# A change to a kernel

A Trainium2 kernel in raw Bass. Each change is traced through the code before it is run; then its result is given, and at the end why.

## The inputs

From the reference program:

~~~python
kernel_name = 'mk_hybrid_d1_jaxref_r4_32e7fc'
~~~

The reference program's inputs, by name, type and shape:

~~~text
L0_attn_a_x: float32 [4, 512, 512]
L0_attn_a_w_in: float32 [6144, 512]
L0_attn_a_w_out: float32 [512, 2048]
L0_attn_b_Wqa: float32 [512, 384]
L0_attn_b_Wqb: float32 [384, 2048]
L0_attn_b_Wkva: float32 [512, 192]
L0_attn_b_Wkvb: float32 [128, 3072]
L0_attn_b_Wo: float32 [2048, 512]
L0_ffn_gate_w: float32 [512, 8]
L0_ffn_w1: float32 [8, 512, 256]
L0_ffn_b1: float32 [8, 256]
L0_ffn_w2: float32 [8, 256, 512]
L0_ffn_b2: float32 [8, 512]
L0_ffn_shared_w1: float32 [512, 512]
L0_ffn_shared_b1: float32 [512]
L0_ffn_shared_w2: float32 [512, 512]
L0_ffn_shared_b2: float32 [512]
~~~

## The kernel

This version passes the check below. Parts that the changes do not touch are left out, as marked.

~~~python
from contextlib import ExitStack
import numpy as np
import concourse.bass as bass
from concourse import mybir
F32 = mybir.dt.float32
F32R = mybir.dt.float32r
BF16 = mybir.dt.bfloat16
I32 = mybir.dt.int32
U32 = mybir.dt.uint32
ALU = mybir.AluOpType
ACT = mybir.ActivationFunctionType
AX = mybir.AxisListType
P = 128
D = 512
KD = D // P
B = 4
S = 512
NT = S // P
# ... lines 19 to 23 left out
E = 8
# ... lines 25 to 27 left out
TILES = B * S * 2 // P + E - 1
# ... lines 29 to 31 left out
STARTS = [0, 2 * NT, 3 * NT, TOKENS]
GROUPS = len(STARTS) - 1
GT = 2 * NT
WCOLS = 2 * (1024 + 1024)
SLOT = WCOLS + 264
HF = 256
# ... lines 38 to 88 left out
def norm_stats_vector(nc, dve, m, n, r, b, tile_loaded=None):
    c = B * r + b
    for t in range(NT):
        if tile_loaded:
            dve.wait_ge(tile_loaded[t], 16)
        nc.vector.bn_stats(m.stats[:, b, t, :], m.x[:, b * NT + t, :]).then_inc(n.stats_done, 1)
    for t in range(NT):
        dve.wait_ge(n.stats_done, c * NT + t + 1)
        nc.vector.bn_aggr(m.moments[:, b, t, :], m.stats[:, b, t, :]).then_inc(n.moments_done, 1)
# ... lines 98 to 101 left out
    nc.vector.reciprocal(m.rstd0[:, b, :], m.root[:, b, :]).then_inc(n.newton, 1)
# ... lines 103 to 107 left out
    nc.vector.tensor_scalar(factor, product_, -0.5, 1.5, ALU.mult, ALU.add).then_inc(n.newton, 1)
# ... lines 109 to 127 left out
def norm_root_scalar(nc, act, m, n, r, b):
    act.wait_ge(n.var_done, B * r + b + 1)
    nc.scalar.activation(m.root[:, b, :], m.var[:, b, :], ACT.Sqrt).then_inc(n.root_done, 1)
# ... lines 131 to 144 left out
OPEN = -1
def nothing(*_):
# ... lines 147 to 179 left out
def attend_tensor(nc, pe, m, a, mla, input_ready, first=nothing, after=nothing):
# ... lines 181 to 213 left out
    def output(v, slot, tiles):
        if tiles[0] == 0:
            pe.wait_ge(a.o_lo, v + 1)
        for t in tiles:
            ge(pe, a.y_added, NT * v + t - 1)
            at = slice(t * P, t * P + P)
            product(nc, m.bank[6 + t % 2][:, :], m.o[HI][:, at], m.o[LO][:, at],
                    m.wo[HI][:, slot, :], m.wo[LO][:, slot, :], True, True).then_inc(a.y_done, 1)
# ... lines 222 to 324 left out
def split_weights(nc, act, m, a, mla, h, part, again, free=nothing):
# ... lines 326 to 335 left out
    if mla and part == 2:
# ... lines 337 to 339 left out
        nc.scalar.activation(m.w[HI][:, dst[0]:dst[1]], m.wo_raw[:, 0:D], ACT.Copy).then_inc(a.w_hi, 1)
    else:
        nc.scalar.activation(m.w[HI][:, dst[0]:dst[1]], m.w_raw[:, src[0]:src[1]], ACT.Copy).then_inc(a.w_hi, 1)
def attend_scalar(nc, act, m, a, mla, free, first=nothing, mid=nothing, after=nothing, prepare=nothing):
# ... lines 344 to 346 left out
    def split_wo(h, odd, again):
        act.wait_ge(a.wo_loaded, 16 * h + 16)
        if again:
            act.wait_ge(a.y_done, 16 * h - 8)
# ... lines 351 to 370 left out
    def step(h, odd, b, n1, new=True, mid=None, hook=nothing):
# ... lines 372 to 398 left out
        if new:
            act.wait_ge(a.proj_done, proj * s + 2)
            if mla:
                nc.scalar.activation(m.xT[HI][0:HALF, b, KQ, :], m.bank[4][0:HALF, :], ACT.Copy).then_inc(a.k_hi, 1)
                if b == 0:
                    act.wait_ge(a.combined, h + 1)
                    if n1:
                        act.wait_ge(a.y_done, 16 * h - 8)
# ... lines 407 to 450 left out
def attend_vector(nc, dve, m, a, mla, first=nothing, mid=nothing, after=nothing):
    proj = a.projections
    def mask_and_max(u, b):
        for t in range(NT):
            out, _ = scores_of(m, t)
            n = (t + 1) * P
            nc.vector.tensor_tensor_reduce(
                out=m.s[:, S_AT[t]:S_AT[t] + n], in0=out[:, 0:n], in1=m.mask[:, S - n:S], scale=-SCALE,
                scalar=FLT_MAX, op0=ALU.add, op1=ALU.min, accum_out=m.top[:, b, t:t + 1]).then_inc(a.masked, 1)
    def add_output(v, b, tiles):
        for t in tiles:
            dve.wait_ge(a.y_done, NT * v + t + 1)
            xt = m.x[:, b * NT + t, :]
            nc.vector.scalar_tensor_tensor(out=xt, in0=m.bank[6 + t % 2][:, :], scalar=m.inv[:, b, t:t + 1],
                                           in1=xt, op0=ALU.mult, op1=ALU.add).then_inc(a.y_added, 1)
# ... lines 466 to 543 left out
def attend_gpsimd(nc, pool, m, a, mla, prepare=nothing):
# ... lines 545 to 556 left out
    def head(h, odd):
# ... lines 558 to 568 left out
        for b in range(B):
# ... lines 570 to 575 left out
            nc.gpsimd.tensor_tensor(m.qf[HALF:P, :], m.ra[HALF:P, :], m.rb[HALF:P, :],
                                    ALU.add).then_inc(a.rope_added, 1)
# ... lines 578 to 591 left out
def load_head(sp, m, a, w_dram, wo_dram, h):
    sp.dma_start(m.w_raw[:, 0:w_dram.shape[2]], w_dram[one(h), :, :].rearrange("h p n -> p (h n)")).then_inc(a.w_loaded, 16)
    sp.dma_start(m.wo_raw[:, 0:D], wo_dram[one(h), :, :].rearrange("h p n -> p (h n)")).then_inc(a.wo_loaded, 16)
def load_values(sp, m, a, wv_dram, pair):
    sp.dma_start(m.vw_raw, wv_dram[one(pair), :, :].rearrange("h p (a n) -> p (h a) n", a=2)).then_inc(a.vw_loaded, 16)
def attend_sync(nc, sp, m, a, mla, w_dram, wo_dram, wv_dram=None, prepare=nothing, after=nothing):
# ... lines 598 to 646 left out
def prepare_gpsimd(nc, pool, m, small):
    def prepare(h, odd, part):
        pool.wait_ge(m.prep_hi, twice_piece(h, odd, part) + 2)
        nc.gpsimd.tensor_tensor(m.raw_lo, m.raw, m.prep_hi_t.bitcast(F32), ALU.subtract).then_inc(m.prep_lo, 2)
        if isinstance(h, int) and h == 0 and part == 1:
# ... lines 652 to 659 left out
            nc.gpsimd.tensor_tensor(m.b2raw, m.b2raw, m.b2both, ALU.add).then_inc(m.b1_split, 1)
# ... lines 661 to 675 left out
def latent_tensor(nc, pe, m, l, f, input_ready, first):
    for b in range(B):
        input_ready(b)
        for c in range(KQ + 2):
            if b == 0 and c == 0:
                pe.wait_ge(l.w_in, 32 * 4)
            if b == 0 and c == KQ - 1:
                pe.wait_ge(f.y_added, NT * B * SHARED)
            if b:
                if c <= KQ:
                    pe.wait_ge(l.lo, (KQ + 1) * (b - 1) + c + 1)
                else:
                    pe.wait_ge(l.rope_out, b)
            for k in range(KD):
                at = slice(k * 384 + c * P, k * 384 + c * P + P) if c < KQ else \
                    slice(k * 192 + HALF * (c - KQ), k * 192 + HALF * (c - KQ) + P)
                w = m.w if c < KQ else m.wo1
                last = product(nc, m.bank[LATENT_BANK[c]][:, :], w[HI][:, at], w[LO][:, at],
                               m.xT[HI][:, b, k, :], m.xT[LO][:, b, k, :], k == 0, k == KD - 1)
            last.then_inc(l.done, 1)
            if c:
                first(b, c - 1)
        pe.wait_ge(l.ckv_out, b + 1)
        ge(pe, l.tok_out, b)
# ... lines 700 to 706 stand in the diff
        act.wait_ge(l.done, (KQ + 2) * b + KQ + 1)
        nc.scalar.activation(m.ckv32[:, :], m.bank[5][:, :], ACT.Copy).then_inc(l.ckv_out, 1)
        first(b, NT - 1)
        act.wait_ge(l.done, (KQ + 2) * (b + 1))
        if b == B - 1:
            then()
        for c in range(KQ + 1):
            out = m.xT[HI][:, b, c, :] if c < KQ else m.ckv[HI][:, b, :]
            nc.scalar.activation(out, m.bank[LATENT_BANK[c]][:, :], ACT.Copy).then_inc(l.hi, 1)
        act.wait_ge(l.tok_done, b + 1)
        if b == 0:
            act.wait_ge(rt.combined, 4 * NT)
# ... lines 719 to 725 stand in the diff
            dve.wait_ge(m.rope_loaded, 32)
        ge(dve, l.rope_added, b)
        rotate(nc, m, m.bank[6]).then_inc(l.rope_out, 1)
    for b in range(B):
        for i in range(OPEN, NT):
            first(b, i)
        if b == B - 1:
            rotary(b)
        for c in range(KQ + 1):
# ... lines 735 to 748 stand in the diff
            combined()
        pool.wait_ge(l.rope_out, b + 1)
        if b:
            pool.wait_ge(l.rope_lo, b)
        if b == B - 1:
            pool.wait_ge(a.w_lo, 3)
        nc.gpsimd.tensor_tensor(m.qf[HALF:P, :], m.ra[HALF:P, :], m.rb[HALF:P, :], ALU.add).then_inc(l.rope_added, 1)
        pool.wait_ge(l.rope_hi, b + 1)
        nc.gpsimd.tensor_tensor(m.xT[LO][HALF:P, b, KQ, :], m.qf[HALF:P, :],
                                m.xT[HI][HALF:P, b, KQ, :].bitcast(F32), ALU.subtract).then_inc(l.rope_lo, 1)
    pool.wait_ge(l.rope_lo, B)
READ = 2
# ... lines 761 to 763 left out
CHAIN = 20
def wide(x, n=E):
    return x.rearrange("p (n a) -> p n a", a=1).to_broadcast([P, x.shape[1], n])
def across(x, n):
    return x.rearrange("p (a e) -> p a e", a=1).to_broadcast([P, n, x.shape[1]])
def group(q):
    return STARTS[q + 1] - STARTS[q], slice(STARTS[q], STARTS[q + 1])
def chained(dve, sem, count):
    def then(op):
# ... lines 773 to 775 left out
    return then
def turned_logits(m, b):
    bank, at = (7, 256) if b < 2 else (4, 0)
    at += (b % 2) * NT * 2 * E
    return m.bank[bank][:, at:at + NT * 2 * E]
def pick_vector(nc, dve, m, g, L, q):
    count = [CHAIN * (GROUPS * L + q)]
    then = chained(dve, g.chain, count)
    n, at = group(q)
    logits, pick1, pick2 = (t[:, 0:n, :] for t in (m.logits, m.pick1, m.pick2))
    def first_of_largest(top, pick, rank):
        then(nc.vector.tensor_reduce(top, logits, axis=AX.X, op=ALU.max))
        then(nc.vector.tensor_tensor(pick, logits, wide(top), ALU.is_equal))
        then(nc.vector.tensor_tensor(pick, pick, across(m.table[:, RAMP], n), ALU.mult))
        then(nc.vector.tensor_reduce(rank, pick, axis=AX.X, op=ALU.max))
        then(nc.vector.tensor_tensor(pick, pick, wide(rank), ALU.is_equal))
    dve.wait_ge(g.logits_done, B * L + STARTS[q + 1] // NT)
    bank, first = (7, 256) if q == 0 else (4, (q - 1) * NT * 2 * E)
    halves = m.bank[bank][:, first:first + n * 2 * E].rearrange("p (n e) -> p n e", e=2 * E)
    then(nc.vector.tensor_copy(pick1, halves[:, :, 0:E]))
    then(nc.vector.tensor_tensor(logits, pick1, halves[:, :, E:2 * E], ALU.add))
    assert count[0] == CHAIN * (GROUPS * L + q) + READ
    first_of_largest(m.top1[:, at], pick1, m.meta[:, at, 1])
    assert count[0] == CHAIN * (GROUPS * L + q) + RANKED + 1
    then(nc.vector.scalar_tensor_tensor(out=logits, in0=pick1, scalar=-FLT_MAX,
                                        in1=logits, op0=ALU.mult, op1=ALU.add))
    first_of_largest(m.top2[:, at], pick2, m.rank[:, 0:n])
    then(nc.vector.tensor_tensor(m.picked[q > 0][:, 0:n, :], pick1, pick2, ALU.add))
    assert count[0] == CHAIN * (GROUPS * L + q) + PICKED
def place_vector(nc, dve, m, g, L, q):
    count = [CHAIN * (GROUPS * L + q) + PICKED]
    then = chained(dve, g.chain, count)
    dve.wait_ge(g.rank_done, GROUPS * L + q + 1)
    n, at = group(q)
    logits, place = m.logits[:, 0:n, :], m.place[:, 0:n, :]
    base = m.base[:, q - 1, :] if q else m.table[:, REGION]
    ranks = m.bank[7][:, 0:n * E].rearrange("p (n e) -> p n e", e=E)
    then(nc.vector.tensor_tensor(place, ranks, across(base, n), ALU.add))
    then(nc.vector.tensor_tensor(m.base[:, q, :], m.bank[7][:, n * E:n * E + E], base, ALU.add))
# ... lines 815 to 819 left out
def gate_vector(nc, dve, m, g, L):
    count = [4 * L]
    then = chained(dve, g.gated, count)
# ... lines 823 to 830 left out
COUNT = slice(2 * E + 16, 2 * E + 16 + TILES)
# ... lines 832 to 835 left out
E_AT, R_AT, END_AT = 0, TILES, 2 * TILES
def tables_vector(nc, dve, m, rt, L):
    count = [TABLES * L]
    then = chained(dve, rt.tabled, count)
# ... lines 840 to 847 left out
    tiles = m.table[:, COUNT].rearrange("p (i a) -> p i a", a=1).to_broadcast([P, TILES, E - 1])
# ... lines 849 to 854 left out
    then(nc.vector.tensor_tensor(over[:, 1, :], m.table[:, COUNT], over[:, 1, :], ALU.subtract))
    then(nc.vector.scalar_tensor_tensor(out=over[:, 1, :], in0=over[:, 0, :], scalar=float(CAP // P),
                                        in1=over[:, 1, :], op0=ALU.mult, op1=ALU.add))
# ... lines 858 to 860 left out
    nc.vector.tensor_scalar(m.esc[:, :], over[:, 0, :], -1.0, float(E), ALU.mult, ALU.add).then_inc(rt.tables_out, 1)
# ... lines 862 to 876 left out
def ffn_tensor(nc, pe, m, n, f, g, rt, a, L, tail=nothing):
    r, s0 = 2 * L + 1, 2 * B * L
    i0 = TILES * L
    def up(v, b, j):
# ... lines 881 to 883 left out
        for k in range(KD):
# ... lines 885 to 888 left out
            at = slice(k * HF + j * P, k * HF + j * P + P)
            last = product(nc, m.bank[j][:, :], w[HI][:, at], w[LO][:, at],
                           m.xT[HI][:, b, k, :], m.xT[LO][:, b, k, :], k == 0, k == KD - 1)
        last.then_inc(f.up_done, 1)
    def down(v, tiles, placed=0):
        s = s0 + v
        if tiles[0] == 0:
            pe.wait_ge(f.h_lo, KH * (s + 1))
            if v == 0:
                pe.wait_ge(f.w2_in, 32 * (L + 1))
            if v == B:
                pe.wait_ge(f.w2b_in, 32 * (L + 1))
        w = m.wo if v < B else m.wob
        for t in tiles:
            if t == 3 and placed:
                pe.wait_ge(g.placed, GROUPS * L + placed)
            ge(pe, f.y_added, NT * s - NT + t + 1)
            for k in range(KH):
                at = slice(t * P, t * P + P)
                last = product(nc, m.bank[Y_BANK[t]][:, :], m.hq[HI][:, HQ_SLOT[v], k, at], m.hq[LO][:, HQ_SLOT[v], k, at],
                               w[HI][:, k, :], w[LO][:, k, :], k == 0, k == KH - 1)
            last.then_inc(f.y_done, 1)
    def norm_tile(b, t):
        norm_tile_tensor(nc, pe, m, n, r, b, t)
    def ready(b):
        pe.wait_ge(n.xt_lo, NT * (B * r + b + 1))
    def logits(b):
        ge(pe, g.lt_out, B * L + b)
        for k in range(KD):
            for part in (HI, LO):
                last = nc.tensor.matmul(m.bank[3][0:2 * E, :], m.gw[:, k, :], m.xT[part][:, b, k, :],
                                        start=k == 0 and part == HI, stop=k == KD - 1 and part == LO)
        last.then_inc(g.lt_done, 1)
    def turn_logits(b):
        pe.wait_ge(g.lt_out, B * L + b + 1)
        for t in range(NT):
            col = t * 2 * E
            last = nc.tensor.transpose(turned_logits(m, b)[:, col:col + 2 * E], m.lt[b % 2][:, t * P:t * P + P],
                                       m.ident[0:2 * E, 0:2 * E])
        last.then_inc(g.logits_done, 1)
    def rank(q):
        pe.wait_ge(g.chain, CHAIN * (GROUPS * L + q) + PICKED)
# ... lines 931 to 940 left out
    def turn(i):
        pe.wait_ge(rt.xs_loaded[i % RING], ring_count(RING, L, i))
        if i == 0:
            pe.wait_ge(g.placed, GROUPS * (L + 1))
        ge(pe, rt.xs_lo, i0 + i - 1)
# ... lines 946 to 949 left out
    def route_up(i, slot):
        pe.wait_ge(rt.xs_lo, i0 + i + 1)
        ge(pe, rt.gelu_done, i0 + i - 1)
        if i < 2:
            pe.wait_ge(f.gelu_done, KH * (s0 + B + 1))
        out = m.bank[i % 2][:, 0:HF]
        for k in range(KD):
            at, w = slice(k * P, k * P + P), slot[:, k * HF:k * HF + HF]
            wl = slot[:, 1024 + k * HF:1024 + k * HF + HF]
            product(nc, out, m.xsT[HI][i % 2][:, at], m.xsT[LO][i % 2][:, at], w, wl, k == 0, False)
        nc.tensor.matmul(out, m.ones[0:2, :], slot[0:2, WCOLS:WCOLS + HF], start=False, stop=True).then_inc(rt.up_done, 1)
    def shared_added(bank):
        pe.wait_ge(f.y_added, NT * (s0 + B) + Y_BANK.index(bank) + 1)
    def turn_hidden(i):
        pe.wait_ge(rt.gelu_done, i0 + i + 1)
        ge(pe, rt.h_lo, i0 + i - 1)
# ... lines 966 to 971 left out
    def route_down(i, slot):
        pe.wait_ge(rt.h_lo, i0 + i + 1)
        ge(pe, rt.y_out, i0 + i - 1)
        if i < 2:
            shared_added(OUT_BANK[i % 2])
        for k in range(KH):
            at = slice(k * P, k * P + P)
            w = slot[:, 2048 + k * D:2048 + k * D + D]
            wl = slot[:, 3072 + k * D:3072 + k * D + D]
            last = product(nc, m.bank[OUT_BANK[i % 2]][:, :], m.hT[HI][:, i % 2, at], m.hT[LO][:, i % 2, at],
                           w, wl, k == 0, k == KH - 1)
        last.then_inc(rt.y_done, 1)
    ready(1)
    pe.wait_ge(m.gw_split, 2)
    pe.wait_ge(m.count_set, COUNT_SET)
    logits(0)
# ... lines 988 to 990 left out
    logits(1)
# ... lines 992 to 1000 left out
    down(0, (0, 1))
    ready(2)
    logits(2)
    down(0, (2, 3), placed=1)
# ... lines 1005 to 1008 left out
    down(1, (0, 1))
    norm_tile(3, 2)
    norm_tile(3, 3)
    down(1, (2, 3))
    ready(3)
    logits(3)
# ... lines 1015 to 1019 left out
    pe.wait_ge(g.placed, GROUPS * L + 2)
    rank(2)
    up(3, 3, 1)
    down(2, (0, 1, 2, 3), placed=3)
    up(B, 0, 0)
    up(B, 0, 1)
    down(3, (0, 1, 2, 3))
    turn(0)
    turn(1)
    down(B, (0, 1))
    pe.wait_ge(rt.tables_out, TABLES_OUT * (L + 1))
# ... lines 1031 to 1037 stand in the diff
            turn(i + 2)
        if i:
            route_down(i - 1, before)
        else:
            down(B, (2, 3))
        turn_hidden(i)
        before = slot
# ... lines 1045 to 1048 left out
    up(B + 2, 2, 1)
    pe.wait_ge(rt.y_out, i0 + TILES)
    down(B + 1, (0, 1, 2, 3))
# ... lines 1052 to 1059 stand in the diff
    def hidden(v, j):
        s, slot = s0 + v, HQ_SLOT[v]
        act.wait_ge(f.up_done, KH * s + j + 1)
        ge(act, f.h_lo, KH * s - KH + j + 1)
        if v == B + 1 and j == 0:
            act.wait_ge(rt.h_turned, i0 + TILES)
# ... lines 1066 to 1068 left out
        if j == 0 and HQ_BEFORE[v] is not None:
            act.wait_ge(f.y_done, NT * (s0 + HQ_BEFORE[v] + 1))
# ... lines 1071 to 1076 left out
    def logits(b):
        act.wait_ge(g.lt_done, B * L + b + 1)
        ge(act, g.logits_done, B * L + b - 1)
        nc.scalar.activation(m.lt[b % 2], m.bank[3][0:2 * E, :], ACT.Copy).then_inc(g.lt_out, 1)
    def tag(q):
        act.wait_ge(g.chain, CHAIN * (GROUPS * L + q) + RANKED)
        n, at = group(q)
        first = STARTS[q] % GT
        nc.scalar.activation(m.rows[q > 0][:, first:first + n, D:ROW], m.meta[:, at, :], ACT.Copy).then_inc(g.tagged, 1)
    def input_hi(i):
        act.wait_ge(rt.turned, i0 + i + 1)
        ge(act, rt.up_done, i0 + i - 1)
        nc.scalar.activation(m.xsT[HI][i % 2], m.bank[T_BANK[i % 2]][:, :], ACT.Copy).then_inc(rt.xs_hi, 1)
    def load(i):
        act.wait_ge(rt.turned, i0 + i - RING + 1)
        act.wait_ge(rt.marked, 2 * (i0 + i - RING + 1))
        block = act.value_load(m.tab[0:1, R_AT + i:R_AT + i + 1], min_val=0, max_val=BLOCKS - 1)
        load_rows(act, m, rt, xs_d, i, block)
    def gelu(i):
        act.wait_ge(rt.up_done, i0 + i + 1)
        ge(act, rt.h_turned, i0 + i - 1)
        nc.scalar.activation(m.hs[:, i % 2, :], m.bank[i % 2][:, 0:HF], ACT.Gelu).then_inc(rt.gelu_done, 1)
    def hidden_hi(i):
        act.wait_ge(rt.h_turned, i0 + i + 1)
        ge(act, rt.y_done, i0 + i - 1)
        nc.scalar.activation(m.hT[HI][:, i % 2, :], m.bank[H_BANK[i % 2]][:, 0:HF], ACT.Copy).then_inc(rt.h_hi, 1)
    logits(0)
    norm_root_scalar(nc, act, m, n, r, 2)
    hidden(0, 0)
    logits(1)
# ... lines 1107 to 1109 left out
    act.wait_ge(a.y_done, NT * B * H)
# ... lines 1111 to 1115 left out
    norm_tile(2, 3)
    logits(2)
    norm_tile(3, 0)
# ... lines 1119 to 1126 stand in the diff
    hidden(3, 0)
    hidden(3, 1)
    hidden(B, 0)
    hidden(B, 1)
    act.wait_ge(f.h_lo, KH * (s0 + B + 1))
    act.wait_ge(f.y_done, NT * (s0 + B))
# ... lines 1133 to 1144 left out
            nc.scalar.activation(m.gap_exp[:, :], m.gap[:, :], ACT.Exp).then_inc(g.exp_done, 1)
        hidden_hi(i)
    for v in range(B + 1, 2 * B):
# ... lines 1148 to 1156 stand in the diff
    def rest(v, j):
        slot = HQ_SLOT[v]
        dve.wait_ge(f.h_hi, KH * (s0 + v) + j + 1)
        nc.vector.tensor_tensor(m.hq[LO][:, slot, j, :], m.hid[:, j, :], m.hq[HI][:, slot, j, :].bitcast(F32),
                                ALU.subtract).then_inc(f.h_lo, 1)
    def add(v, tiles=range(NT)):
        b = v % B
        if v < B and b < 2:
            dve.wait_ge(rt.restaged, GT * L + NT * (b + 1))
        for t in tiles:
            dve.wait_ge(f.y_done, NT * (s0 + v) + t + 1)
            xt = m.x[:, b * NT + t, :]
            nc.vector.tensor_tensor(xt, m.bank[Y_BANK[t]][:, :], xt, ALU.add).then_inc(f.y_added, 1)
    def norm_tile(b, t):
        norm_tile_vector(nc, dve, m, n, r, b, t)
    def input_lo(i):
        dve.wait_ge(rt.xs_hi, i0 + i + 1)
        nc.vector.tensor_tensor(m.xsT[LO][i % 2], m.bank[T_BANK[i % 2]][:, :], m.xsT[HI][i % 2].bitcast(F32),
                                ALU.subtract).then_inc(rt.xs_lo, 1)
    def mark(i):
        rows = m.xs[i % RING]
        nc.vector.tensor_scalar(m.first[:, i % 2:i % 2 + 1], rows[:, D + 1:D + 2], m.esc[:, i:i + 1], -float(B * S),
                                ALU.is_equal, ALU.mult).then_inc(rt.marked, 1)
        dve.wait_ge(rt.marked, 2 * (i0 + i) + 1)
        nc.vector.scalar_tensor_tensor(out=m.ids[:, i % IDS:i % IDS + 1], in0=m.first[:, i % 2:i % 2 + 1],
                                       scalar=rows[:, D:D + 1], in1=m.table[:, PADS.start + i:PADS.start + i + 1],
                                       op0=ALU.add, op1=ALU.min).then_inc(rt.marked, 1)
    def hidden_lo(i):
        dve.wait_ge(rt.h_hi, i0 + i + 1)
        nc.vector.tensor_tensor(m.hT[LO][:, i % 2, :], m.bank[H_BANK[i % 2]][:, 0:HF],
                                m.hT[HI][:, i % 2, :].bitcast(F32), ALU.subtract).then_inc(rt.h_lo, 1)
    def output(i):
        expert = dve.value_load(m.tab[0:1, E_AT + i:E_AT + i + 1], min_val=0, max_val=E - 1)
        dve.wait_ge(rt.y_done, i0 + i + 1)
        if i >= Y_RING:
            dve.wait_ge(rt.y_stored[i % Y_RING], ring_count(Y_RING, L, i - Y_RING))
        nc.vector.tensor_tensor(m.yb[i % Y_RING], m.bank[OUT_BANK[i % 2]][:, :],
                                m.b2[:, bass.ds(expert % 2, 1), :].rearrange("p a n -> p (a n)"),
                                ALU.add).then_inc(rt.y_out, 1)
# ... lines 1196 to 1214 left out
    add(0)
    norm_tile(3, 0)
    norm_tile(3, 1)
    add(1, (0, 1))
# ... lines 1219 to 1221 left out
    add(1, (2, 3))
# ... lines 1223 to 1230 left out
    add(2)
    rest(B, 0)
    rest(B, 1)
    add(3)
# ... lines 1235 to 1239 left out
    add(B, (0, 1))
    for i in range(TILES):
# ... lines 1242 to 1246 left out
        else:
            add(B, (2, 3))
# ... lines 1249 to 1256 left out
    add(B + 1)
    combine_vector(nc, dve, m, rt, L, 0)
    rest(B + 3, 0)
    rest(B + 3, 1)
# ... lines 1261 to 1272 stand in the diff
    for t in range(NT):
        i = NT * b + t
        c = TOKENS * L + i
        xt = m.x[:, i, :]
        for k in range(2):
            if k:
                dve.wait_ge(rt.combined, 2 * c + 1)
            nc.vector.scalar_tensor_tensor(out=xt, in0=m.ys[L][b][k][t], scalar=m.g12[:, k, i:i + 1],
                                           in1=xt, op0=ALU.mult, op1=ALU.add).then_inc(rt.combined, 1)
    dve.wait_ge(rt.combined, 2 * (TOKENS * L + NT * (b + 1)))
def scale_scalar(nc, act, m, rt, g, L, b):
    act.wait_ge(g.gated, 4 * (L + 1))
    act.wait_ge(rt.ys_in[b], YS_LOADS[b] * (L + 1))
    for t in range(NT):
        i = NT * b + t
        for k in range(2):
            y = m.ys[L][b][k][t]
            nc.scalar.activation(y, y, ACT.Copy, scale=m.g12[:, k, i:i + 1]).then_inc(rt.scaled, 1)
def sum_gpsimd(nc, pool, m, rt, L, b):
    for t in range(NT):
        c = (TOKENS - NT) * L + NT * (b - 1) + t
        pool.wait_ge(rt.scaled, 2 * c + 2)
        first, second = (m.ys[L][b][k][t] for k in range(2))
        nc.gpsimd.tensor_tensor(first, first, second, ALU.add).then_inc(rt.summed, 1)
    pool.wait_ge(rt.summed, (TOKENS - NT) * L + NT * b)
def gather_vector(nc, dve, m, f, rt, L, b):
    dve.wait_ge(f.y_added, NT * (2 * B * L + B + b + 1))
    for t in range(NT):
        dve.wait_ge(rt.summed, (TOKENS - NT) * L + NT * (b - 1) + t + 1)
        xt = m.x[:, NT * b + t, :]
        nc.vector.tensor_tensor(xt, m.ys[L][b][0][t], xt, ALU.add).then_inc(rt.combined, 2)
    dve.wait_ge(rt.combined, 2 * (TOKENS * L + NT * (b + 1)))
YS_LOADS = [32, 32, 128, 32]
IDS = 8
def ffn_gpsimd(nc, pool, m, n, f, g, rt, a, L, xs_d, ys_d):
    r = 2 * L + 1
    i0 = TILES * L
    def restage(i):
# ... lines 1311 to 1313 left out
        nc.gpsimd.tensor_scalar(m.rows[0][:, i, 0:D], m.x[:, i, :], m.moments[:, b, t, 0:1], m.rstd[:, b, t:t + 1],
                                ALU.subtract, ALU.mult).then_inc(rt.restaged, 1)
    def scatter(i):
        if i in STARTS:
            q = STARTS.index(i)
            pool.wait_ge(g.placed, GROUPS * L + q + 1)
            pool.wait_ge(g.tagged, GROUPS * L + q + 1)
# ... lines 1321 to 1326 left out
    def scatter_out(i):
        pool.wait_ge(rt.marked, 2 * (i0 + i + 1))
        pool.wait_ge(rt.y_out, i0 + i + 1)
# ... lines 1330 to 1334 left out
    pool.wait_ge(m.filled, 32 * PIECES)
    for i in range(TOKENS):
# ... lines 1337 to 1343 stand in the diff
    eng.dma_start(m.xs[i % RING], rows).then_inc(rt.xs_loaded[i % RING], 16)
def load_split(sp, ws, piece, at, dst, sem):
    for part in (HI, LO):
        src = ws[piece, :, 1024 * part + at.start:1024 * part + at.stop]
        sp.dma_start(dst[part].bitcast(F32), src).then_inc(sem, 16)
# ... lines 1349 to 1360 stand in the diff
            for dst, tiles in m.ys_parts[L][b][k]:
                sp.dma_start(dst, rows[k, b, :, tiles, :]).then_inc(rt.ys_in[b], 16)
# ... lines 1363 to 1365 left out
    load_split(sp, ws, 2 * E + 3, whole, [t[:, :] for t in m.wob_flat], f.w2b_in)
    sp.wait_ge(a.proj_done, a.projections * B * H)
    load_split(sp, ws, 2 * E, whole, [t[:, 0:1024] for t in m.w], f.w1_in)
    sp.wait_ge(a.y_done, NT * B * H)
    load_split(sp, ws, 2 * E + 1, whole, m.wo1, f.w2_in)
    sp.wait_ge(a.av_done, B * H)
# ... lines 1372 to 1378 stand in the diff
    sp.wait_ge(rt.scattered[1], 32 * GT * (L + 1))
    for i in range(RING):
        if i == 2:
# ... lines 1382 to 1397 stand in the diff
        load_output(b)
    if L == 0:
        sp.wait_ge(f.up_done, KH * (s0 + 2 * B))
        after()
        sp.wait_ge(f.y_done, NT * (s0 + 2 * B))
# ... lines 1403 to 1414 left out
class AttendSems:
    def __init__(self, sem, mla):
# ... lines 1417 to 1439 left out
        self.y_done = sem("y_done")
# ... lines 1441 to 1453 left out
class LatentSems:
    def __init__(self, sem):
# ... lines 1456 to 1465 left out
        self.rope_lo = sem("rope_lo")
class GateSems:
    def __init__(self, sem):
# ... lines 1469 to 1471 left out
        self.chain = sem("chain")
# ... lines 1473 to 1477 left out
class RouteSems:
    def __init__(self, sem):
# ... lines 1480 to 1483 left out
        self.w_ready = sem("w_ready")
# ... lines 1485 to 1489 left out
        self.up_done = sem("up_done")
# ... lines 1491 to 1494 left out
        self.y_done = sem("y_done")
# ... lines 1496 to 1501 left out
class ExpertSems:
    def __init__(self, sem):
# ... lines 1504 to 1507 left out
        self.up_done = sem("up_done")
# ... lines 1509 to 1511 left out
        self.y_done = sem("y_done")
# ... lines 1513 to 1515 left out
def program(nc, x_in, wa, wva, woa, wb, wob, rope, gate, b1, wr, b1r, b2r, b2s, table, out):
    with ExitStack() as ctx:
        def sb(name, shape, dt=F32):
            return ctx.enter_context(nc.sbuf_tensor(name, shape, dt))
        places = {}
# ... lines 1521 to 1555 left out
        m.stats = sb("stats", [P, B, NT, 6])
        m.moments = sb("moments", [P, B, NT, 2])
        m.var, m.root, m.rstd0, m.rstd = (sb(n, [P, B, NT]) for n in ("var", "root", "rstd0", "rstd"))
        m.newt = sb("newt", [P, B, 3, NT])
        arena = rounded("arena", [P, 2 * SLOT])
        m.slots = arena[:, :].rearrange("p (s n) -> p s n", s=2)
# ... lines 1562 to 1574 left out
        m.b2 = sb("b2", [P, 2, D])
# ... lines 1576 to 1606 left out
        m.logits, m.pick1, m.pick2, m.place = (spare[0][:, 64 * i:64 * i + 64].rearrange("p (n e) -> p n e", e=E) for i in range(4))
# ... lines 1608 to 1616 left out
        m.esc, m.first, m.ids = sb("esc", [P, TILES]), sb("first", [P, 2]), sb("ids", [P, IDS], U32)
# ... lines 1618 to 1623 left out
        m.bank = [ctx.enter_context(nc.psum_tensor(f"bank{i}", [P, 512], F32)) for i in range(8)]
# ... lines 1625 to 1631 left out
        ws, bi, bs, ys_d = (nc.dram_tensor(n, shape, F32, kind="Internal").ap() for n, shape in (
# ... lines 1633 to 1635 left out
        a1, a2 = AttendSems(named("attn"), False), AttendSems(named("mla"), True)
        lat = LatentSems(named("latent"))
        g = GateSems(named("gate"))
        f, rt = ExpertSems(named("expert")), RouteSems(named("route"))
        block = ctx.enter_context(nc.Block())
        @block.sync
        def _(sp):
# ... lines 1643 to 1647 left out
            load_head(sp, m, a1, wa, woa, 0)
            load_values(sp, m, a1, wva, 0)
# ... lines 1650 to 1658 left out
            def store_biases():
                sp.wait_ge(m.b1_split, 3)
                sp.dma_start(bi[:, 0, :], m.b1hi.bitcast(F32)).then_inc(m.bias_stored, 16)
                sp.dma_start(bi[:, 1, :], m.b1lo.bitcast(F32)).then_inc(m.bias_stored, 16)
                sp.dma_start(bs, m.b2raw).then_inc(m.bias_stored, 16)
            def load_wkva():
                first = slice(512, 1024)
                load_split(sp, ws, 2 * E + 5, first, [t[:, 0:512] for t in m.wo1], lat.w_in)
                load_split(sp, ws, 2 * E + 6, slice(0, 256), [t[:, 512:768] for t in m.wo1], lat.w_in)
            def load_wqa():
                load_split(sp, ws, 2 * E + 4, slice(0, 1024), [t[:, 0:1024] for t in m.w], lat.w_in)
                load_split(sp, ws, 2 * E + 5, slice(0, 512), [t[:, 1024:1536] for t in m.w], lat.w_in)
            attend_sync(nc, sp, m, a1, False, wa, woa, wva, prepare_sync(sp, m, wr, ws, xs_d), store_biases)
            ffn_sync(nc, sp, m, n, f, g, rt, a1, 0, ws, bi, bs, xs_d[0], ys_d, load_wkva, load_wqa)
# ... lines 1673 to 1677 left out
            ffn_sync(nc, sp, m, n, f, g, rt, a2, 1, ws, bi, bs, xs_d[1], ys_d)
# ... lines 1679 to 1687 left out
        def _(pool):
# ... lines 1689 to 1692 left out
            nc.gpsimd.tensor_copy(m.blank[:, D:D + 2], m.table[:, PAD]).then_inc(m.zeros_set, 2)
            attend_gpsimd(nc, pool, m, a1, False, prepare_gpsimd(nc, pool, m, small_loaded))
            ffn_gpsimd(nc, pool, m, n, f, g, rt, a1, 0, xs_d[0], ys_d)
# ... lines 1696 to 1700 left out
            latent_gpsimd(nc, pool, m, lat, a2, lambda b: sum_gpsimd(nc, pool, m, rt, 0, b), lambda: [rest_weights(nc, pool, m, a2, True, 0, part) for part in range(3)],
# ... lines 1702 to 1704 left out
            pool.wait_ge(a2.v_lo, B * H)
            ffn_gpsimd(nc, pool, m, n, f, g, rt, a2, 1, xs_d[1], ys_d)
        places = {(1, i): (0, i) for i in range(NT)}
# ... lines 1708 to 1728 stand in the diff
        def _(act):
            def root(r):
                return lambda b: norm_root_scalar(nc, act, m, n, r, b)
# ... lines 1732 to 1748 stand in the diff
            ffn_scalar(nc, act, m, n, f, g, rt, a2, 1, xs_d[1])
        @block.vector
        def _(dve):
            def stats(r):
                def measured(b):
                    if r == 0 and b:
                        dve.wait_ge(x_loaded[b], 16)
                    norm_stats_vector(nc, dve, m, n, r, b, x0_loaded if r == b == 0 else None)
                return measured
            def start(r):
                return lambda b: norm_start_vector(nc, dve, m, n, r, b)
            def both(r):
                def begun(b):
                    stats(r)(b)
                    start(r)(b)
                return begun
# ... lines 1765 to 1784 stand in the diff
        @block.tensor
        def _(pe):
            def tile(r):
                return lambda b, t: norm_tile_tensor(nc, pe, m, n, r, b, t)
            def ready(r):
                return lambda b: pe.wait_ge(n.xt_lo, NT * (B * r + b + 1))
# ... lines 1791 to 1800 stand in the diff
                last = b if b == 0 else B - 1
                pe.wait_ge(lat.lo, (KQ + 1) * (last + 1))
                pe.wait_ge(lat.rope_lo, last + 1)
            def a1_banks():
                pe.wait_ge(a1.q_lo, B * H)
                pe.wait_ge(a1.k_lo, B * H)
            def a2_banks():
                pe.wait_ge(a2.nope_out, B * H)
                pe.wait_ge(a2.rope_out, B * H)
                pe.wait_ge(a2.k_lo, B * H)
# ... lines 1811 to 1819 stand in the diff
def kernel(**inputs):
    import concourse.bacc as bacc
# ... lines 1822 to 1824 left out
    def tiles(w, cols):
        return w.reshape(-1, P, cols).transpose(1, 0, 2)
# ... lines 1827 to 1830 left out
    wo_a = arr("L0_attn_a_w_out").T.reshape(H, DH, D)
# ... lines 1832 to 1837 left out
    wob = arr("L0_attn_b_Wo").reshape(H, DH, D)
    sw1, sb1, sw2 = arr("L0_ffn_shared_w1"), arr("L0_ffn_shared_b1"), arr("L0_ffn_shared_w2")
    def up_rows(w):
        return w.reshape(-1, KD, P, HF).transpose(0, 2, 1, 3).reshape(-1, P, KD * HF)
    def down_rows(w):
        return w.reshape(-1, KH, P, D).transpose(0, 2, 1, 3).reshape(-1, P, KH * D)
    b1 = sb1.reshape(SHARED, KH, P).transpose(2, 0, 1)
    shared = np.stack([up_rows(sw1.reshape(D, 2, HF).transpose(1, 0, 2)), down_rows(sw2.reshape(2, HF, D))], axis=1).reshape(2 * SHARED, P, 1024)
    experts = np.stack([up_rows(arr("L0_ffn_w1")), down_rows(arr("L0_ffn_w2"))], axis=1).reshape(2 * E, P, 1024)
    latent = np.concatenate([tiles(arr("L0_attn_b_Wqa"), 384).reshape(P, -1), tiles(wkva, 192).reshape(P, -1),
                             np.zeros((P, 1792), np.float32)], axis=1)
    wr = np.concatenate([experts, shared, latent.reshape(P, 4, 1024).transpose(1, 0, 2)])
    b2s = np.broadcast_to(arr("L0_ffn_shared_b2"), (E, D))
# ... lines 1851 to 1858 left out
    arrays = {
        "x_in": c(arr("L0_attn_a_x")), "wa": c(wqk), "wva": c(wv), "woa": c(wo_a),
        "wb": c(wb), "wob": c(wob), "rope": c(rope), "gate": c(tiles(arr("L0_ffn_gate_w"), E)),
# ... lines 1862 to 1865 left out
    args = [nc.dram_tensor("dram_" + k, v.shape, mybir.dt.from_np(v.dtype), kind="ExternalInput").ap() for k, v in arrays.items()]
    args.append(nc.dram_tensor("dram_out", (B, S, D), F32, kind="ExternalOutput").ap())
    program(nc, *args)
    r = run_bass_kernel_spmd(nc, [{"dram_" + k: v for k, v in arrays.items()}], core_ids=[0])
    return r.results[0]["dram_out"]
~~~

## The check

Each version is built for the chip and then run in the instruction-level simulator with its race detector on. The run must end, and the outputs must be finite and agree with the reference within bounds. A version can fail by a data race, a semaphore race, a deadlock, NaN or inf, wrong values, a read of memory that it has not written, or a refusal by the build. The simulator fills memory that was never written with NaN and refuses most reads of bytes that still belong to an earlier tile. The race detector takes semaphore waits and drains, with what follows from them, as order. Queue order serves between TensorE's matmuls and transposes, except in the row-tile case below; on another engine it does not order a compute instruction's write after an earlier compute instruction's read, whatever the distance. It also counts as data races, when nothing orders them, two engines on one PSUM bank and 32-partition quadrant, reads included; two matmuls from different row tiles of one tiling mode into one bank and quadrant; and two Pool instructions in which different Q7 cores both read or both write the same 16 partitions, the cores being counted from each operand's start partition. A wait on an engine's compute instruction covers its earlier compute instructions. Most reads of SBUF or PSUM bytes last written under another tensor's name are refused, padding included.

## Change 1, to the kernel above

~~~diff
--- before.py
+++ after.py
@@ -700,7 +700,7 @@
         for t in range(NT):
             last = nc.tensor.transpose(m.bank[7][:, t * P:t * P + P], m.ckv32[:, t * P:t * P + P], m.ident[:, :])
         last.then_inc(l.tok_done, 1)
-def latent_scalar(nc, act, m, l, rt, first, then):
+def latent_scalar(nc, act, m, l, rt, first, scale, then):
     for b in range(B):
         for i in range(OPEN, NT - 1):
             first(b, i)
@@ -719,7 +719,9 @@
         nc.scalar.activation(m.ctok[:, b, :], m.bank[7][:, :], ACT.Copy).then_inc(l.tok_out, 1)
         act.wait_ge(l.rope_added, b + 1)
         nc.scalar.activation(m.xT[HI][HALF:P, b, KQ, :], m.qf[HALF:P, :], ACT.Copy).then_inc(l.rope_hi, 1)
-def latent_vector(nc, dve, m, l, first):
+        if b == 0:
+            scale()
+def latent_vector(nc, dve, m, l, first, begin):
     def rotary(b):
         dve.wait_ge(l.done, (KQ + 2) * (b + 1))
         if b == 0:
@@ -735,14 +737,15 @@
             dve.wait_ge(l.hi, (KQ + 1) * b + c + 1)
             lo, hi = (m.xT[LO][:, b, c, :], m.xT[HI][:, b, c, :]) if c < KQ else (m.ckv[LO][:, b, :], m.ckv[HI][:, b, :])
             nc.vector.tensor_tensor(lo, m.bank[LATENT_BANK[c]][:, :], hi.bitcast(F32), ALU.subtract).then_inc(l.lo, 1)
+        if b + 2 < B:
+            begin(b + 2)
         if b < B - 1:
             rotary(b)
 def latent_gpsimd(nc, pool, m, l, a, sum_up, then, combined):
     for b in range(B):
-        if b + 2 < B:
-            if b:
-                pool.wait_ge(l.rope_lo, b)
-            sum_up(b + 2)
+        if b == 1:
+            pool.wait_ge(l.rope_lo, b)
+            sum_up(B - 1)
         if b == B - 1:
             pool.wait_ge(l.rope_lo, b)
             then()
@@ -1031,7 +1034,7 @@
     before = None
     for i in range(TILES):
         expert = pe.value_load(m.tab[0:1, E_AT + i:E_AT + i + 1], min_val=0, max_val=E - 1)
-        pe.wait_ge(rt.w_ready, 48 * expert + 48 * (E * L + 1))
+        pe.wait_ge(rt.w_ready, 64 * expert + 64 * (E * L + 1))
         slot = m.slots[:, bass.ds(expert % 2, 1), :].rearrange("p a n -> p (a n)")
         route_up(i, slot)
         if i + 2 < TILES:
@@ -1052,8 +1055,12 @@
     up(B + 3, 3, 0)
     up(B + 3, 3, 1)
     down(B + 2, (0, 1, 2, 3))
-    tail(0)
-    down(B + 3, (0, 1, 2, 3))
+    down(B + 3, (0, 1))
+    tail(0, (0, 1))
+    down(B + 3, (2,))
+    tail(0, (2,))
+    down(B + 3, (3,))
+    tail(0, (3,))
 def ffn_scalar(nc, act, m, n, f, g, rt, a, L, xs_d, root=nothing, tail=nothing):
     r, s0 = 2 * L + 1, 2 * B * L
     i0 = TILES * L
@@ -1119,8 +1126,8 @@
     norm_tile(3, 1)
     norm_tile(3, 2)
     norm_tile(3, 3)
+    logits(3)
     tag(1)
-    logits(3)
     hidden(2, 0)
     hidden(2, 1)
     tag(2)
@@ -1148,9 +1155,9 @@
         hidden(v, 0)
         hidden(v, 1)
     root(0)
-    for b in range(1, B if L else 2):
+    tail(0)
+    for b in range(1, B if L else 3):
         scale_scalar(nc, act, m, rt, g, L, b)
-    tail(0)
 def ffn_vector(nc, dve, m, n, f, g, rt, a, L, stats=nothing, start=nothing, tail=nothing):
     r, s0 = 2 * L + 1, 2 * B * L
     i0 = TILES * L
@@ -1261,12 +1268,17 @@
     stats(0)
     start(0)
     add(B + 2)
-    tail(0)
+    tail(0, (0, 1))
+    if not L:
+        add(B + 3, (0, 1))
+        tail(0, (2,))
+        add(B + 3, (2,))
+        tail(0, (3,))
+        add(B + 3, (3,))
     if L:
         gather_vector(nc, dve, m, f, rt, L, 1)
         gather_vector(nc, dve, m, f, rt, L, 2)
-    add(B + 3)
-    if L:
+        add(B + 3)
         gather_vector(nc, dve, m, f, rt, L, 3)
 def combine_vector(nc, dve, m, rt, L, b):
     dve.wait_ge(rt.ys_in[b], YS_LOADS[b] * (L + 1))
@@ -1337,7 +1349,7 @@
         scatter(i)
     for i in range(TILES):
         scatter_out(i)
-    for b in range(1, B if L else 2):
+    for b in range(1, B if L else 3):
         sum_gpsimd(nc, pool, m, rt, L, b)
 def load_rows(eng, m, rt, xs_d, i, block):
     rows = xs_d.rearrange("(r p) d -> r p d", p=P)[bass.ds(block, 1), :, :].rearrange("r p d -> p (r d)")
@@ -1349,12 +1361,19 @@
 def ffn_sync(nc, sp, m, n, f, g, rt, a, L, ws, bi, bs, xs_d, ys_d, between=nothing, after=nothing):
     r, s0, i0 = 2 * L + 1, 2 * B * L, TILES * L
     whole = slice(0, 1024)
+    def load_up(e):
+        s = e % 2
+        sp.dma_start(m.slots[:, s, 0:2048].bitcast(F32), ws[2 * e, :, :]).then_inc(rt.w_ready, 16)
+        sp.dma_start(m.slots[0:2, s, WCOLS:WCOLS + HF].bitcast(F32), bi[e, :, :]).then_inc(rt.w_ready, 16)
+    def load_down(e):
+        s = e % 2
+        sp.dma_start(m.slots[:, s, 2048:WCOLS].bitcast(F32), ws[2 * e + 1, :, :]).then_inc(rt.w_ready, 16)
+    def load_bias(e):
+        sp.dma_start(m.b2[:, e % 2, :], bs[e:e + 1, :].to_broadcast([P, D])).then_inc(rt.w_ready, 16)
     def load_slot(e):
-        s = e % 2
-        sp.dma_start(m.slots[:, s, 0:WCOLS].bitcast(F32).rearrange("p (a n) -> p a n", a=2),
-                     ws[2 * e:2 * e + 2, :, :].rearrange("a p n -> p a n")).then_inc(rt.w_ready, 16)
-        sp.dma_start(m.slots[0:2, s, WCOLS:WCOLS + HF].bitcast(F32), bi[e, :, :]).then_inc(rt.w_ready, 16)
-        sp.dma_start(m.b2[:, s, :], bs[e:e + 1, :].to_broadcast([P, D])).then_inc(rt.w_ready, 16)
+        load_up(e)
+        load_down(e)
+        load_bias(e)
     def load_output(b):
         rows = ys_d[0:2 * B * S, :].rearrange("(k b p t) d -> k b p t d", k=2, b=B, t=NT)
         for k in range(2):
@@ -1372,7 +1391,7 @@
     load_split(sp, ws, 2 * E + 2, whole, (m.pt_hi[:, 0:1024], m.pt_lo[:, 0:1024]), f.w1b_in)
     sp.wait_ge(m.bias_stored, 48)
     if L:
-        sp.wait_ge(rt.w_ready, 48 * E)
+        sp.wait_ge(rt.w_ready, 64 * E)
     sp.wait_ge(rt.scattered[0], 32 * GT * (L + 1))
     load_slot(0)
     sp.wait_ge(rt.tables_out, TABLES_OUT * (L + 1))
@@ -1382,16 +1401,20 @@
             sp.wait_ge(f.up_done, KH * (s0 + B + 1))
         block = sp.value_load(m.tab[0:1, R_AT + i:R_AT + i + 1], min_val=0, max_val=BLOCKS - 1)
         load_rows(sp, m, rt, xs_d, i, block)
-    sp.wait_ge(rt.w_ready, 48 * (E * L + 1))
+    sp.wait_ge(rt.w_ready, 64 * (E * L + 1))
     load_slot(1)
     load_split(sp, ws, 2 * E + 2, whole, [t[:, 0:1024] for t in m.w], f.w1_in)
     sp.wait_ge(f.y_done, NT * (s0 + B))
     between()
     for e in range(2, E):
         end = sp.value_load(m.tab[0:1, END_AT + e - 2:END_AT + e - 1], min_val=1, max_val=TILES)
-        sp.wait_ge(rt.w_ready, 48 * (E * L + e))
+        sp.wait_ge(rt.w_ready, 64 * (E * L + e))
+        sp.wait_ge(rt.up_done, end + i0)
+        load_up(e)
+        sp.wait_ge(rt.y_done, end + i0)
+        load_down(e)
         sp.wait_ge(rt.y_out, end + i0)
-        load_slot(e)
+        load_bias(e)
     for i in range(TILES - Y_RING, TILES):
         sp.wait_ge(rt.y_stored[i % Y_RING], ring_count(Y_RING, L, i))
     for b in range(B if L else B - 1):
@@ -1708,21 +1731,31 @@
         places.update({(2, t): (1, t // 2) for t in range(NT)})
         places.update({(3, t): (1, 2 + t // 2) for t in range(NT)})
         later = {(b + 1, t): (b, t) for b in range(B - 1) for t in range(NT)}
-        def woven(r, stats, start, tile):
+        def woven_first(stats, start, tile):
             def first(b, i):
-                if r == 0:
-                    if b == 0 and i == OPEN:
-                        stats(1)
-                        start(1)
-                elif i == OPEN and b < B - 1:
-                    stats(b + 1)
-                    start(b + 1)
-                for (batch, t), place in (later if r else places).items():
+                if b == 0 and i == OPEN:
+                    stats(1)
+                    start(1)
+                for (batch, t), place in places.items():
                     if place == (b, i):
                         tile(batch, t)
-                        if t == NT - 1 and r == 0 and batch < B - 1:
+                        if t == NT - 1 and batch < B - 1:
                             start(batch + 1)
-                if r == 0 and (b, i) in ((0, 2), (1, OPEN)):
+                if (b, i) in ((0, 2), (1, OPEN)):
+                    stats(b + 2)
+            return first
+        def woven(collect, stats, start, tile):
+            def first(b, i):
+                if b == 0 and i == OPEN:
+                    collect(1)
+                    stats(1)
+                    start(1)
+                for (batch, t), place in later.items():
+                    if place == (b, i):
+                        tile(batch, t)
+                if b + 2 < B and i == 0:
+                    collect(b + 2)
+                if b + 2 < B and i == 1:
                     stats(b + 2)
             return first
         @block.scalar
@@ -1732,17 +1765,14 @@
             def tile(r):
                 return lambda b, t: norm_tile_scalar(nc, act, m, n, r, b, t)
             def tiles(r):
-                return lambda b: [tile(r)(b, t) for t in range(NT)]
+                return lambda b, ts=range(NT): [tile(r)(b, t) for t in ts]
             root(0)(0)
             tiles(0)(0)
-            attend_scalar(nc, act, m, a1, False, nothing, woven(0, root(0), nothing, tile(0)), root(1), tiles(1),
+            attend_scalar(nc, act, m, a1, False, nothing, woven_first(root(0), nothing, tile(0)), root(1), tiles(1),
                           prepare_scalar(nc, act, m, small_loaded))
             ffn_scalar(nc, act, m, n, f, g, rt, a1, 0, xs_d[0], root(2), tiles(2))
-            def root_and_scale(b):
-                root(2)(b)
-                if b + 1 < B:
-                    scale_scalar(nc, act, m, rt, g, 0, b + 1)
-            latent_scalar(nc, act, m, lat, rt, woven(2, root_and_scale, nothing, tile(2)),
+            latent_scalar(nc, act, m, lat, rt, woven(nothing, root(2), nothing, tile(2)),
+                          lambda: scale_scalar(nc, act, m, rt, g, 0, B - 1),
                           lambda: [split_weights(nc, act, m, a2, True, 0, part, False) for part in range(3)])
             attend_scalar(nc, act, m, a2, True, lambda i: act.wait_ge(lat.done, (KQ + 2) * B), nothing, root(3),
                           tiles(3))
@@ -1765,20 +1795,17 @@
             def tile(r):
                 return lambda b, t: norm_tile_vector(nc, dve, m, n, r, b, t)
             def tiles(r):
-                def after(b):
-                    for t in range(NT):
+                def after(b, ts=range(NT)):
+                    for t in ts:
                         tile(r)(b, t)
                 return after
             both(0)(0)
             tiles(0)(0)
             dve.wait_ge(m.const_set, CONSTS)
-            attend_vector(nc, dve, m, a1, False, woven(0, stats(0), start(0), tile(0)), both(1), tiles(1))
+            attend_vector(nc, dve, m, a1, False, woven_first(stats(0), start(0), tile(0)), both(1), tiles(1))
             dve.wait_ge(small_loaded, SMALL)
-            def finished(b):
-                gather_vector(nc, dve, m, f, rt, 0, b)
-                stats(2)(b)
             ffn_vector(nc, dve, m, n, f, g, rt, a1, 0, stats(2), start(2), tiles(2))
-            latent_vector(nc, dve, m, lat, woven(2, finished, start(2), tile(2)))
+            latent_vector(nc, dve, m, lat, woven(lambda b: gather_vector(nc, dve, m, f, rt, 0, b), stats(2), start(2), tile(2)), start(2))
             dve.wait_ge(lat.rope_added, B)
             attend_vector(nc, dve, m, a2, True, nothing, both(3), tiles(3))
             ffn_vector(nc, dve, m, n, f, g, rt, a2, 1)
@@ -1791,10 +1818,10 @@
             def ready_and_banks(b):
                 ready(0)(b if b < 2 else B - 1)
             def behind(r, bank_free):
-                def after(i):
+                def after(i, ts=range(NT)):
                     if i == 0:
                         bank_free()
-                    for t in range(NT):
+                    for t in ts:
                         tile(r)(i, t)
                 return after
             def latents_ready(b):
@@ -1811,9 +1838,9 @@
             pe.wait_ge(m.const_set, CONSTS)
             for t in range(NT):
                 tile(0)(0, t)
-            attend_tensor(nc, pe, m, a1, False, ready_and_banks, woven(0, nothing, nothing, tile(0)), behind(1, a1_banks))
+            attend_tensor(nc, pe, m, a1, False, ready_and_banks, woven_first(nothing, nothing, tile(0)), behind(1, a1_banks))
             ffn_tensor(nc, pe, m, n, f, g, rt, a1, 0, behind(2, nothing))
-            latent_tensor(nc, pe, m, lat, f, ready(2), woven(2, nothing, nothing, tile(2)))
+            latent_tensor(nc, pe, m, lat, f, ready(2), woven(nothing, nothing, nothing, tile(2)))
             pe.wait_ge(m.rezeroed, 2)
             attend_tensor(nc, pe, m, a2, True, latents_ready, nothing, behind(3, a2_banks))
             ffn_tensor(nc, pe, m, n, f, g, rt, a2, 1)
~~~

### Trace

1. The hunks in order.
   - `latent_scalar` gains `scale()` after batch 0's `rope_hi`.
   - `latent_vector` gains `begin(b + 2)`.
   - `latent_gpsimd` sums only batch 3, at b == 1.
   - The PE `w_ready` wait goes from 48 to 64 per expert.
   - The last `down(B + 3)` and `tail(0)` are interleaved on PE and on DVE.
   - `tag(1)` and `logits(3)` swap on ACT.
   - `ffn_scalar` runs `tail(0)` first, then scales batches 1 and 2. `ffn_gpsimd` sums batches 1 and 2.
   - The slot load splits into up, bias row, down and b2, with separate waits.
   - `woven` splits into `woven_first` and a new `woven`. The tile helpers take `ts`.

2. Slot load shapes. `WCOLS` is 4096. The old DMA put two pieces of 2048 columns side by side. Now `slots[:, s, 0:2048]` takes `ws[2 * e]` and `slots[:, s, 2048:WCOLS]` takes `ws[2 * e + 1]`. `route_up` reads 0:1024 and 1024:2048, and `route_down` reads 2048 and 3072 onward. The bytes land in the same places, on legal SBUF and DRAM operands.

3. Counts on `w_ready`. Four DMAs of 16 give 64 per expert. For L=0, expert 0 needs 64, expert 3 needs 256 and expert 7 needs 512. For L=1, expert 0 needs 64 * 9 = 576. Can increments of two experts mix? SP waits 64 before `load_slot(1)`, and `64 * (E * L + e)` before `load_up(e)`. Only one expert's loads are ever in flight, so 64 * (e + 1) is met only by all four. The L=1 start waits `64 * E` = 512. No mix.

4. Overwrite of a live slot. `load_up(e)` writes columns 0:2048 and the bias row, which only `route_up` reads. It waits `rt.up_done >= end + i0`, where `end` is the end of expert e-2, and each `route_up` increments by one on its last matmul. `load_down(e)` waits `y_done` at the same count, on the last matmul of `route_down`. `load_bias(e)` waits `y_out`, the DVE instruction that reads `m.b2`. Each reader is covered. DVE sees the new b2 through PE's `w_ready` wait followed by `y_done`.

5. Can this split hang? For e = 2, `y_done >= end` needs `route_down(end-1)`, issued after `route_up(end)`. That tile belongs to expert 1, whose wait of 128 is met by `load_slot(1)`. The old code needed `y_out` at that count before any part of the load, so the new waits are weaker or equal. No new cycle.

6. ACT swap. `logits(3)` needs `lt_done` 4 and `logits_done` 2 for L=0. PE reaches `logits(3)` after `norm_tile(3, 3)`, `down(1, (2, 3))` and `ready(3)`. ACT's norm tiles all precede `logits(3)`, and `down(1)` needs `add(0)`, which needs `restaged` 4. The printed consumer of `tagged` is pool's `scatter`, where q = 1 starts at i = 8, while restaging serves the first 8 tiles. The order of restage and scatter calls is left out, but batches 0 and 1 belong to q = 0, whose tag is not moved. `m.lt[1]` is reused after batch 1's transposes, since `logits_done` 2 covers them. `tag(1)` keeps its own chain wait.

7. PE tail. `down(B + 3, (0, 1))` waits `h_lo`, produced by `rest(B + 3, ...)` before `add(B + 2)`. Its `y_added` waits are NT*s-3 and NT*s-2, and tiles 2 and 3 need NT*s-1 and NT*s. All come from `add(B + 2)`, which precedes DVE's `tail(0, (0, 1))`. PE therefore never waits on `add(B + 3)` there, and DVE's add of tiles 0 and 1 needs only a `down` issued before PE's tile 0. ACT runs tiles 0 to 3 in order. No cycle.

8. Might a norm transpose land in a Y bank that still holds an unadded `down(B + 3)`? `norm_tile_tensor`'s bank and `Y_BANK` are left out. The passing middle part already has PE run `down(1, (0, 1))` followed by norm tiles while Y results are outstanding, but for another batch; the printed lines show no overlap. This remains an unseen point, not a finding.

9. Scale and sum. Scales run for b = 1, 2 in `ffn_scalar`, then b = 3 at the end of latent batch 0. `scaled` reaches 8, 16, 24. Pool's waits are 2c+2 with c from 0 to 11, in the same batch order. `ys_in[2]` comes from SP's loop over 0..2. SP's waits there are on pool stores issued before the sums. Batch 3's load is in left-out lines, but its `ys_in` wait stays inside `scale_scalar`.

10. Batch 3 cycle check. ACT's scale 3 follows `rope_hi` 1. Pool at b = 1 waits `rope_lo` 1, its own, then sums. DVE's gather 3 is at (1, 0), after `rotary(0)`. The chain rotary(0), rope_added, rope_hi, scale, sum, gather runs forward. DVE's tile (2, 0) before the gather needs ACT's tile at (1, 0), which follows the scale and does not need the gather.

11. Norm order in latent. DVE does gather, stats and start for batch 1 at (0, OPEN), gather 2 at (0, 0), stats 2 at (0, 1) and start 2 after the lo loop. Then come gather 3 at (1, 0), stats 3 at (1, 1) and start 3 at the end of b = 1. ACT's root 1 is at (0, OPEN), root 2 at (0, 1) and root 3 at (1, 1). Root 2 waits `var_done` for batch 2; DVE reaches that after tile (1, 1), whose ACT part precedes root 2. Tiles of batch 2 sit at (1, t), after start 2. Batch 3's sit at (2, t), after start 3.

12. Do stats overwrite moments pool still reads? Each gather waits `summed` from pool, which follows all restaging, and a wait on an engine's compute instruction covers its earlier compute instructions. The gather's closing `combined` wait (16, 24, 32) orders `bn_stats` after the x updates. The Trainium skill's VectorE page says the DRAIN after each op does not make a same-engine read-after-write safe, and lists a semaphore among what does. ACT's `combined >= 4 * NT` = 16 still means gather 1 is done, before `ctok` is written.

13. `woven_first` keeps the r == 0 branches unchanged. `nothing(*_)` accepts the extra tail and collect arguments. `ffn_vector` still runs `add(B + 3)` once per layer: under `not L` in three parts, otherwise once before gather 3.

14. Forecast: no fault is shown. The riskiest new access is the early `load_up(e)` into a slot, closed by `sp.wait_ge(rt.up_done, end + i0)`. The remaining doubt is the left-out norm bank beside the interleaved `down(B + 3)`. A pass is expected.

Verdict before the run: it passes the check (chance of passing: 82 in 100).

### Result

The version failed with a data race.

~~~text
PsumBankConflict: PSUM bank conflict (core 0): PE WRITE(bank4) and the earlier DVE READ(bank4) both use PSUM bank 4, partitions 0-31, and nothing orders them: the earlier instruction is DVE instruction #1553 and engine PE is only synchronized with DVE instructions through #1551.
Prior Instruction I-6747 : DVE TensorTensor wait:S[gate_chain]>=21 out=[dt.float32@spare_pt_hi_72_set:[[352, 128], [1, 32]]] in=[dt.float32@spare_pt_hi_72_set+64:[[352, 128], [1, 32]], dt.float32@bank4_set+8:[[512, 128], [16, 4], [1, 8]]] op=AluOpType.add  update:S[gate_chain]++1
Current Instruction I-13475 :  PE Matmult wait:S[gate_lt_out]>=4 out=[dt.float32@bank4_set+64:[[512, 128], [1, 16]]] in=[dt.float32@ident_set:[[128, 16], [1, 16]], dt.float32@xn_set:[[1024, 16], [1, 128]]] start_tensor_calc=True stop_tensor_calc=True is_transpose=True tile_size=(32, 128) tile_position=(0, 0) 
~~~

## Trying a fix

PE's transpose of batch 3, which waits only `gate_lt_out >= 4`, writes bank 4 from column 64. DVE #1553 reads bank 4 from column 8; it waits `gate_chain >= 21` and raises it to 22, so it is the second step of `pick_vector` for L=0, q=1. PE knows DVE only through #1551. Before the change, ACT's `tag(1)` waited for `RANKED`, past that read, ahead of `logits(3)`, and `lt_out` 4 carried this to PE. Moving `logits(3)` ahead of `tag(1)` broke the chain, which step 6 missed. PE must learn of count `CHAIN * (GROUPS * L + 1) + READ`, 22 here. A wait in `turn_logits` supplies it in both layers and keeps the swap. Batches 0 to 2 finish before their group's pick starts.

~~~diff
--- before.py
+++ after.py
@@ -924,4 +924,6 @@
         last.then_inc(g.lt_done, 1)
     def turn_logits(b):
+        if b == B - 1:
+            pe.wait_ge(g.chain, CHAIN * (GROUPS * L + 1) + READ)
         pe.wait_ge(g.lt_out, B * L + b + 1)
         for t in range(NT):
~~~

The wait covers both of q = 1's reads of bank 4, the copy and the add, before batch 3's transposes. It should not hang: the passing kernel already held `lt_out` 4 behind a later count of the same chain. Each chain step is expected to wait for the one before, so later increments are ordered. The remaining risk is a second fault, most likely the unseen norm bank beside the interleaved `down(B + 3)`. Chance of passing: 80 in 100.

The patched version passed the check.

The pass confirms that order before batch 3's transposes was all that the check missed; it was not run on a chip. The patch cures the fault and keeps the swap. Waiting in ACT's `logits(3)` before it raises `lt_out` would also serve. That each chain step waits for the last rests on the left-out body of `chained`. No run tested the other hunks alone.

## Why change 1 failed

Disjoint columns do not help: the check's rules and the PSUM page of the Trainium skill both make bank and quadrant the unit. The asserts give `RANKED` = 2 + 5 - 1 = 6, so `tag(1)` waited for count 26, past the 22 to which the read raises the chain. By that page, accesses that coincide raise `PSUM_COLLISION` and mostly give the reader wrong data, so DVE could pick from wrong logits on a chip when the two coincide (not run).

The trace in hindsight. Step 6 went wrong. It examined the swap for deadlock, for the `tagged` consumer and for reuse of `m.lt[1]`, and closed with "`tag(1)` keeps its own chain wait." That is true of `tag(1)`, but the wait no longer stands ahead of `logits(3)`. The step never followed `lt_out` to its reader `turn_logits(3)`, nor asked which PSUM bank that writes.

The printed code was enough to raise the hazard. `turned_logits` gives bank 4 for `b >= 2`, `pick_vector` reads `m.bank[4]` for q = 1, and `turn_logits` had one wait, `pe.wait_ge(g.lt_out, B * L + b + 1)`. ACT's own `logits_done` wait of 2 for batch 3 covers PE's earlier transposes, not DVE's read. Where PE calls `turn_logits(3)`, and so whether `rank(1)` stands before it, is in left-out lines; the message settles that no earlier wait covers the read.

Step 14's "no fault is shown" and its forecast of a pass were therefore false. It named the early `load_up(e)` as the riskiest access and the left-out norm bank as the remaining doubt. The patched version passed with both left as they were.

To carry over. When two blocks on one engine queue swap places, take each semaphore raised by the block moved earlier. Check whether its waiters, or the moved block's own accesses, relied on a wait in the block it passed, counting PSUM conflicts between two engines by bank and quadrant and not by column.
